# A change to a kernel

A Trainium2 kernel in raw Bass. Each change is traced through the code before it is run; then its result is given, and at the end why.

## The inputs

From the reference program:

~~~python
kernel_name = 'mk_prb_d1_jaxref_r8_7d2ec1'
~~~

The reference program's inputs, by name, type and shape:

~~~text
L0_attn_x: float32 [8, 512, 256]
L0_attn_Wq: float32 [256, 2048]
L0_attn_Wk: float32 [256, 512]
L0_attn_Wv: float32 [256, 512]
L0_attn_Wo: float32 [2048, 256]
L0_ffn_SU_ug: float32 [256]
L0_ffn_SU_dp: float32 [1024]
L0_ffn_Wscale_ug: float32 [2048]
L0_ffn_Wscale_dp: float32 [256]
L0_ffn_W_up: float32 [1024, 256]
L0_ffn_W_gate: float32 [1024, 256]
L0_ffn_W_down: float32 [256, 1024]
~~~

## The kernel

This version passes the check below. Parts that the changes do not touch are left out, as marked.

~~~python
import concourse.bass as bass
from concourse import mybir
from contextlib import ExitStack
def attention_and_ffn_block(
    nc: bass.Bass,
    x: bass.AP,
    wq: bass.AP,
    wk: bass.AP,
    wv: bass.AP,
    wo: bass.AP,
    su_in: bass.AP,
    su_mid: bass.AP,
    scale_gate_up: bass.AP,
    scale_down: bass.AP,
    w_gate_up: bass.AP,
    w_down: bass.AP,
    cos: bass.AP,
    sin: bass.AP,
    hadamard: bass.AP,
    identity: bass.AP,
    out: bass.AP,
):
    fp32 = mybir.dt.float32
    f32r = mybir.dt.float32r
    i8 = mybir.dt.int8
    ALU = mybir.AluOpType
    ACT = mybir.ActivationFunctionType
    AX = mybir.AxisListType
    P = 128
    BATCH, T, C = x.shape
    NH, NKV, D = 32, 8, 64
    HALF = D // 2
    REP = NH // NKV
    CT = C // P
    TT = T // P
    F = w_down.shape[0]
    FT = F // P
    STEPS = NKV * TT
    EPS = 1e-5
    MASKED = -3.0e38
    KV_PER_TILE = P // HALF
    SIDES = NKV // KV_PER_TILE
    ROPE_JOBS = [("k", 0), ("q", 0), ("q", 1), ("q", 2), ("q", 3), ("q", 4), ("k", 1), ("q", 5), ("q", 6), ("q", 7)]
    JOBS = len(ROPE_JOBS)
    K_STACKED = 4 * 16
    Q_STACKED = REP * 2 * 16
    def job(kind, n):
        return ROPE_JOBS.index((kind, n))
    NEXT = 1
    LAST_SLOT = STEPS + 2
    ROPE_SLOTS = {("q", 4, 0): (3, 5), ("k", 1, 0): (7, 9), ("q", 5, 0): (11, 13),
                  ("q", 6, 0): (15, 17), ("q", 7, 0): (19, 21), ("k", 0, NEXT): (29, 31)}
    NORM_SLOT = 24
    WQ_SPLIT_IN_FFN = {1: 2, 2: 3, 3: 4}
    WQ_SPLIT_SLOT = {4: 5, 11: 6, 17: 7}
    WO_SPLIT_SLOT = {2: 0, 3: 1, **{4 * g + 4: g for g in range(2, NKV)}}
    def rope_jobs(b, n, stage):
        return [(kind, m, b + ahead) for (kind, m, ahead), slots in ROPE_SLOTS.items()
                if slots[stage] == n and b + ahead < BATCH]
    def fillers(b, n):
        found = []
        if 0 < n < TT - 1:
            found.append(("v", b, 0, n + 1))
        for part in range(2):
            found += [(kind, row, m, part) for kind, m, row in rope_jobs(b, n, part)]
        if n in (STEPS + 1, STEPS + 2) and b + 1 < BATCH:
            found.append(("q", b + 1, 0, n - STEPS - 1))
        if n >= TT + 3 and n % TT == 3:
            found.append(("wo", b, n // TT - 1, 0))
        if n >= 2 * TT + 1 and n % TT == 1:
            found.append(("wo", b, n // TT - 2, 1))
        if n == NORM_SLOT + 1 and b + 1 < BATCH:
            found += [("x", b + 1, 0, c) for c in range(CT)]
        return found
    HIDDEN_AFTER = {0: [0, 1], 1: [2, 3], 2: [4, 5], 3: [6, 7]}
    USES = [("x", 0, 0, 0), ("x", 0, 0, 1), ("k", 0, 0, 0), ("k", 0, 0, 1), ("q", 0, 0, 0), ("q", 0, 0, 1)]
    for b in range(BATCH):
        for n in range(4):
            for j in HIDDEN_AFTER[n]:
                if n and j == HIDDEN_AFTER[n][0]:
                    USES += [("q", b, n, 0), ("gate", b, j, 0), ("q", b, n, 1), ("up", b, j, 0)]
                else:
                    USES += [("gate", b, j, 0), ("up", b, j, 0)]
                if b and not n:
                    USES.append(("wo", b - 1, NKV - 1, j))
        USES += [("v", b, 0, 0), ("v", b, 0, 1)]
        for n in range(LAST_SLOT + 1):
            USES += fillers(b, n)
    USES += [("wo", BATCH - 1, NKV - 1, part) for part in range(2)]
    TURN = {what: u for u, what in enumerate(USES)}
    assert len(TURN) == len(USES)
    def place(*what):
        return TURN[what] % 2, TURN[what] + 1
    def stacked(b, g, semaphores, each):
        return semaphores[g % 2], (b * (NKV // 2) + g // 2 + 1) * each
    ctx = ExitStack()
    with ctx:
        def sb(name, shape, dt=fp32):
            return ctx.enter_context(nc.sbuf_tensor(name, shape, dt))
        def sem(name):
            return ctx.enter_context(nc.semaphore(name))
        with ExitStack() as prologue:
            wq_stage = prologue.enter_context(nc.sbuf_tensor("wq_stage", [P, 2, 2, CT, 2 * P], fp32))
            wo_stage = prologue.enter_context(nc.sbuf_tensor("wo_stage", [P, 2, 2, REP // 2, C], fp32))
            kv_stage = prologue.enter_context(nc.sbuf_tensor("kv_stage", [P, 2, CT, NKV * D], fp32))
        wq_ring = sb("wq_ring", [P, 2, 2, CT, 2 * P], f32r)
        wo_ring = sb("wo_ring", [P, 2, 2, REP // 2, C], f32r)
        wk_lo = sb("wk_lo", [P, CT, NKV * D], f32r)
        wv_lo = sb("wv_lo", [P, CT, NKV * D], f32r)
        wk_p = [sb("wk_hi", [P, CT, NKV * D], f32r), wk_lo]
        wv_p = [sb("wv_hi", [P, CT, NKV * D], f32r), wv_lo]
        wgu_p = [sb(f"wgu_{s}", [P, CT, 2 * F], f32r) for s in ("hi", "lo")]
        wd_p = [sb(f"wd_{s}", [P, FT, C], f32r) for s in ("hi", "lo")]
        wq_split_d = nc.dram_tensor("wq_split_d", [NKV, P, 2, CT, 2 * P], fp32).ap()
        wo_split_d = nc.dram_tensor("wo_split_d", [NKV, P, 2, REP // 2, C], fp32).ap()
        rope_sb = sb("rope_sb", [P, 2, T])
        ident = sb("ident", [P, P])
        later_key = sb("later_key", [P, REP, P], i8)
        diagonal_key = sb("diagonal_key", [P, REP, P], i8)
        masked = sb("masked", [P, 1])
        su_in_sb = sb("su_in_sb", [P, CT])
        su_mid_sb = sb("su_mid_sb", [P, FT])
        x_in = sb("x_in", [P, TT, C])
        acc = sb("acc", [P, TT, C])
        stats = sb("stats", [P, TT, 6])
        moments = sb("moments", [P, TT, 2])
        spare = sb("spare", [P, 1])
        var_eps = sb("var_eps", [P, TT])
        std = sb("std", [P, TT])
        rstd = sb("rstd", [P, TT])
        xt_p = [sb(f"xt_{s}", [P, CT, T], f32r) for s in ("hi", "lo")]
        v_sb = sb("v_sb", [P, TT, NKV * D])
        prod = sb("prod", [P, 4, T])
        with ExitStack() as prologue:
            gu_stage = prologue.enter_context(nc.sbuf_tensor("gu_stage", [P, CT, 2 * F], fp32))
        v_step = sb("v_step", [P, TT - 1, NKV * D])
        staging_rest = sb("staging_rest", [P, CT * 2 * F - (TT - 1) * NKV * D])
        qy = sb("qy", [P, 2, 2, T])
        q_stack = sb("q_stack", [P, 2, REP // 2, T])
        k_stack = sb("k_stack", [P, 2, T])
        ky = sb("ky", [P, 2, T])
        h_p = [[t[:, n, :] for n in range(2)] for t in (sb("h_hi", [P, 2, T], f32r), sb("h_lo", [P, 2, T], f32r))]
        negmax = sb("negmax", [P, 2, REP])
        rowsum = sb("rowsum", [P, 2, REP])
        rinv = sb("rinv", [P, 2, REP])
        e_sb = sb("e_sb", [P, 2, REP, P])
        pt_sb = sb("pt_sb", [P, 4, REP, P])
        p_cur = sb("p_cur", [P, 4, REP, P])
        scale_d_b = sb("scale_d_b", [P, C])
        had = sb("had", [P, 2, P])
        o_p = [sb(f"o_{s}", [P, REP // 2, T], f32r) for s in ("hi", "lo")]
# ... lines 152 to 159 left out
        S = ctx.enter_context(nc.psum_tensor("S", [P, 2, 2, 2, 2 * P], fp32))
        TR = ctx.enter_context(nc.psum_tensor("TR", [P, REP, P], fp32))
        O = ctx.enter_context(nc.psum_tensor("O", [P, 512], fp32))
        PROJ = ctx.enter_context(nc.psum_tensor("PROJ", [P, 2, 512], fp32))
        S4 = S[:, :, :, :, :].rearrange("p a b h k -> p (a b) (h k)")
        def s_heads(n, which):
            return S[:, n % 2, :, :, which * P:(which + 1) * P].rearrange("p b h k -> p (b h) k")
        ident_in = sem("ident_in")
        consts_in = sem("consts_in")
# ... lines 169 to 233 left out
        def wait_apart(eng, name, semaphore, value):
            eng.wait_ge(semaphore, value)
            eng.sem_inc(waited[name], 1)
        block = ctx.enter_context(nc.Block())
        CONSTS = 5
# ... lines 239 to 241 left out
            def load_wq(b, m):
                u = b * NKV + m
                if u >= 2:
                    row, n = divmod(u - 2, NKV)
                    wait_apart(sp, "sp", prod_done, row * 2 * JOBS + 2 * job("q", n) + 2)
                    if not row:
                        sp.wait_ge(wq_saved[n % 2], 16 * (n // 2 + 1))
                if not b:
                    sp.dma_start(wq_stage[:, m % 2, 1, :, :], tiles(wq[:, m * 2 * P:(m + 1) * 2 * P])
                                 ).then_inc(wq_raw[m % 2], 16)
                else:
                    sp.dma_start(wq_ring[:, m % 2, :, :, :].bitcast(fp32), wq_split_d[m, :, :, :, :]).then_inc(wq_loaded[m % 2], 16)
            def save_wq(m):
                wait_apart(sp, "sp", wq_split, m + 1)
                sp.dma_start(wq_split_d[m, :, :, :, :], wq_ring[:, m % 2, :, :, :].bitcast(fp32)).then_inc(wq_saved[m % 2], 16)
            def load_wo(b, g):
                w = b * NKV + g
                if w >= 2:
                    row, n = divmod(w - 2, NKV)
                    wait_apart(sp, "sp", wo_added, (row + 1) * 2 * NKV + 2 * n + 2)
                    if not row:
                        sp.wait_ge(wo_saved[n % 2], 16 * (n // 2 + 1))
                if not b:
                    sp.dma_start(wo_stage[:, g % 2, 1, :, :], wo[g * 2 * P:(g + 1) * 2 * P, :].rearrange("(m p) c -> p m c", p=P)
                                 ).then_inc(wo_raw[g % 2], 16)
                else:
                    sp.dma_start(wo_ring[:, g % 2, :, :, :].bitcast(fp32), wo_split_d[g, :, :, :, :]).then_inc(wo_loaded[g % 2], 16)
            def save_wo(g):
                wait_apart(sp, "sp", wo_split, g + 1)
                sp.dma_start(wo_split_d[g, :, :, :, :], wo_ring[:, g % 2, :, :, :].bitcast(fp32)).then_inc(wo_saved[g % 2], 16)
# ... lines 272 to 291 left out
                def stack_k(n):
                    side, j = divmod(n, KV_PER_TILE)
                    wait_apart(sp, "sp", rotated, (b * JOBS + job("k", side) + 1) * 2)
                    if n >= 2:
                        wait_apart(sp, "sp", s_ready, b * STEPS + TT * (n - 1))
                    for quad in range(4):
                        sp.dma_start(k_stack[HALF * quad:HALF * (quad + 1), n % 2, :],
                                     ky[HALF * j:HALF * (j + 1), quad % 2, :]).then_inc(k_stacked[n % 2], 16)
                def stack_q(n):
                    wait_apart(sp, "sp", rotated, (b * JOBS + job("q", n) + 1) * 2)
                    if n >= 2:
                        wait_apart(sp, "sp", s_ready, b * STEPS + TT * (n - 1))
                    for r in range(REP):
                        for part in range(2):
                            at = D * (r // 2) + HALF * part
                            sp.dma_start(q_stack[at:at + HALF, n % 2, r % 2, :],
                                         qy[HALF * r:HALF * (r + 1), n % 2, part, :]
                                         ).then_inc(q_stacked[n % 2], 16)
# ... lines 310 to 399 left out
                def normalise(n):
                    wait_apart(pool, "pool", rinv_done, b * STEPS + n + 1)
                    e = e_sb[:, n % 2, :, :]
                    r = rinv[:, n % 2, :].rearrange("p (r o) -> p r o", o=1).to_broadcast([P, REP, P])
                    nc.gpsimd.tensor_tensor(e, e, r, ALU.mult).then_inc(norm_done, 1)
                def mask(n):
                    wait_apart(pool, "pool", t_copied, b * STEPS + n + 1)
                    if n >= 4:
                        pool.wait_ge(pv_done, b * STEPS + n - 3)
                    nc.gpsimd.affine_select(out=p_cur[:, n % 4, :, :], in_=pt_sb[:, n % 4, :, :], compare_op=ALU.is_ge,
                                            fill=0.0, base=0, pattern=[[0, REP], [1, P]],
                                            channel_multiplier=-1).then_inc(p_masked, 1)
                def value_step(i):
                    pool.wait_ge(v_done, b * TT + i + 1)
                    nc.gpsimd.tensor_tensor(v_step[:, i - 1, :], v_sb[:, i, :], v_sb[:, i - 1, :], ALU.subtract
                                            ).then_inc(v_stepped, 1)
# ... lines 416 to 431 left out
        def _(act):
# ... lines 433 to 437 left out
            act.dma_start(rope_sb[:, 1, :], sin).then_inc(consts_in, 16)
            def deviation(row):
                act.wait_ge(var_done, row + 1)
                nc.scalar.activation(std[:, :], var_eps[:, :], ACT.Sqrt).then_inc(std_done, 1)
            def load_table(function):
                nc.scalar.activation(spare[:, :], ident[:, 0:1], function)
            def x_high(row, c):
                bank, filled = place("x", row, 0, c)
                act.wait_ge(proj_ready, filled)
                nc.scalar.activation(xt_p[0][:, c, :], PROJ[:, bank, :], ACT.Copy).then_inc(xt_hi_done, 1)
            def wq_high(m):
                act.wait_ge(wq_raw[m % 2], 16 * (m // 2 + 1))
                nc.scalar.activation(wq_ring[:, m % 2, 0, :, :], wq_stage[:, m % 2, 1, :, :], ACT.Copy, scale=D ** -0.5
                                     ).then_inc(wq_hi_done, 1)
            def wo_high(g):
                act.wait_ge(wo_raw[g % 2], 16 * (g // 2 + 1))
                nc.scalar.activation(wo_ring[:, g % 2, 0, :, :], wo_stage[:, g % 2, 1, :, :], ACT.Copy
                                     ).then_inc(wo_hi_done, 1)
            deviation(0)
            act.wait_ge(wk_in, 16)
            nc.scalar.activation(wk_p[0][:, :, :], kv_stage[:, 0, :, :], ACT.Copy).then_inc(w_hi, 1)
            x_high(0, 0)
            x_high(0, 1)
            wq_high(0)
            for n in range(CT * 4):
                c, k = divmod(n, 4)
                act.wait_ge(fold_scaled, n + 1)
                nc.scalar.activation(wgu_p[0][:, c, k * 512:(k + 1) * 512], folded[:, n % 2, :], ACT.Copy
                                     ).then_inc(fold_hi, 1)
            wq_high(1)
            act.wait_ge(wv_in, 16)
            nc.scalar.activation(wv_p[0][:, :, :], kv_stage[:, 1, :, :], ACT.Copy).then_inc(w_hi, 1)
            def wd_high(n):
                act.wait_ge(wd_scaled, n + 1)
                nc.scalar.activation(wd_p[0][:, 2 * n:2 * n + 2, :], wd_full[:, 2 * n:2 * n + 2, :], ACT.Copy
                                     ).then_inc(wd_hi_done, 1)
            for b in range(BATCH):
                def v_copy(i):
                    bank, filled = place("v", b, 0, i)
                    act.wait_ge(proj_ready, filled)
                    nc.scalar.activation(v_sb[:, i, :], PROJ[:, bank, :], ACT.Copy).then_inc(v_done, 1)
                def silu(j):
                    bank, filled = place("gate", b, j, 0)
                    act.wait_ge(proj_ready, filled)
                    if j >= 1:
                        act.wait_ge(h_done, b * FT + j)
                    nc.scalar.activation(silu_sb, PROJ[:, bank, :], ACT.Silu).then_inc(silu_done, 1)
                def exps(n):
                    act.wait_ge(max_done, b * STEPS + n + 1)
                    for r in range(REP):
                        last = nc.scalar.activation(e_sb[:, n % 2, r, :], s_heads(n, 1)[:, r, :], ACT.Exp,
                                                    bias=negmax[:, n % 2, r:r + 1],
                                                    accum_out=rowsum[:, n % 2, r:r + 1])
                    last.then_inc(exp_done, 1)
                def t_copy(n):
                    act.wait_ge(t_ready, b * STEPS + n + 1)
                    if n >= 4:
                        act.wait_ge(pv_done, b * STEPS + n - 3)
                    nc.scalar.activation(pt_sb[:, n % 4, :, :], TR[:, :, :], ACT.Copy).then_inc(t_copied, 1)
                def o_copy(pair):
                    i = 2 * pair % TT
                    act.wait_ge(pv_done, b * STEPS + 2 * pair + 2)
                    nc.scalar.activation(o_p[0][:, :, i * P:(i + 2) * P],
                                         O[:, :].rearrange("p (m q) -> p m q", m=2), ACT.Copy
                                         ).then_inc(o_copied, 1)
                def h_high(j):
                    act.wait_ge(h_done, b * FT + j + 1)
                    if j >= 2:
                        act.wait_ge(down_done, b * FT + j - 1)
                    nc.scalar.activation(h_p[0][j % 2], h_sb[j % 2], ACT.Copy).then_inc(h_hi_done, 1)
                silu(0)
                silu(1)
                h_high(0)
                if not b:
                    for n in range(FT // 2):
                        wd_high(n)
                for n in range(1, 4):
                    hidden = HIDDEN_AFTER[n]
                    for j in hidden:
                        silu(j)
                        h_high(j - 1)
                    if not b:
                        wq_high(WQ_SPLIT_IN_FFN[n])
                h_high(FT - 1)
                if b + 1 < BATCH:
                    deviation(b + 1)
                load_table(ACT.Exp)
                v_copy(0)
                v_copy(1)
                for n in range(LAST_SLOT + 1):
                    for kind, row, m, part in fillers(b, n):
                        if kind == "v":
                            v_copy(part)
                        elif kind == "x" and part == 0:
                            x_high(row, part)
                    if 2 <= n <= STEPS + 1:
                        t_copy(n - 2)
                    if n < STEPS:
                        exps(n)
                    if n == STEPS - 1 and b + 1 < BATCH:
                        load_table(ACT.Silu)
                    for kind, row, m, part in fillers(b, n):
                        if kind == "x" and part == 1:
                            x_high(row, part)
                    if n >= 4 and n % 2 == 0:
                        o_copy((n - 4) // 2)
                    if not b and n in WQ_SPLIT_SLOT:
                        wq_high(WQ_SPLIT_SLOT[n])
                    if not b and n in WO_SPLIT_SLOT:
                        wo_high(WO_SPLIT_SLOT[n])
        @block.vector
        def _(dve):
            def low(dst, full, high):
                return nc.vector.tensor_tensor(dst, full, high.bitcast(fp32), ALU.subtract)
            def low_scaled(dst, full, high):
                return nc.vector.scalar_tensor_tensor(out=dst, in0=full, scalar=D ** -0.5, in1=high.bitcast(fp32),
                                                      op0=ALU.mult, op1=ALU.subtract)
            dve.sem_inc(wo_added, 2 * NKV)
            def row_stats(row):
                dve.wait_ge(x_loaded, row * 16 + 16)
                for t in range(TT):
                    last = nc.vector.bn_stats(stats[:, t, :], x_in[:, t, :])
                last.then_inc(stats_done, 1)
                wait_apart(dve, "dve", stats_done, row + 1)
                for t in range(TT):
                    last = nc.vector.bn_aggr(moments[:, t, :], stats[:, t, :])
                last.then_inc(moments_done, 1)
                dve.wait_ge(moments_done, row + 1)
                nc.vector.tensor_scalar(var_eps[:, :], moments[:, :, 1], EPS, None, ALU.add).then_inc(var_done, 1)
            def row_rstd(row):
                dve.wait_ge(std_done, row + 1)
                nc.vector.reciprocal(rstd[:, :], std[:, :]).then_inc(rstd_done, 1)
            def row_normalised(row):
                dve.wait_ge(rstd_done, row + 1)
                for t in range(TT):
                    nc.vector.tensor_scalar(xn[:, t, :], x_in[:, t, :], moments[:, t, 0:1], rstd[:, t:t + 1],
                                            ALU.subtract, ALU.mult).then_inc(xn_done, 1)
            def x_low(row, c):
                bank, _ = place("x", row, 0, c)
                dve.wait_ge(xt_hi_done, row * CT + c + 1)
                low(xt_p[1][:, c, :], PROJ[:, bank, :], xt_p[0][:, c, :]).then_inc(xt_done, 1)
            def products(row, kind, n, part):
                j = job(kind, n)
                bank, filled = place(kind, row, n, part)
                if part == 0 and (j or row):
                    dve.wait_ge(rotated, (row * JOBS + j) * 2)
                dve.wait_ge(proj_ready, filled)
                both = PROJ[:, bank, :].rearrange("p (a t) -> p a t", a=1).to_broadcast([P, 2, T])
                nc.vector.tensor_tensor(prod[:, 2 * part:2 * part + 2, :], both, rope_sb[:, :, :], ALU.mult
                                        ).then_inc(prod_done, 1)
            def o_low(row, pair):
                i = 2 * pair % TT
                dve.wait_ge(o_copied, (row * STEPS) // 2 + pair + 1)
                low(o_p[1][:, :, i * P:(i + 2) * P], O[:, :].rearrange("p (m q) -> p m q", m=2),
                    o_p[0][:, :, i * P:(i + 2) * P]).then_inc(o_split, 1)
            def wq_low(m):
                dve.wait_ge(wq_hi_done, m + 1)
                low_scaled(wq_ring[:, m % 2, 1, :, :], wq_stage[:, m % 2, 1, :, :], wq_ring[:, m % 2, 0, :, :]
                           ).then_inc(wq_split, 1)
            def wo_low(g):
                dve.wait_ge(wo_hi_done, g + 1)
                low(wo_ring[:, g % 2, 1, :, :], wo_stage[:, g % 2, 1, :, :], wo_ring[:, g % 2, 0, :, :]
                    ).then_inc(wo_split, 1)
            def wo_add(row, g, part):
                bank, filled = place("wo", row, g, part)
                k = 2 * g + part
                dve.wait_ge(proj_ready, filled)
                if k >= 2:
                    dve.wait_ge(wo_added, (row + 1) * 2 * NKV + k - 1)
                a = acc[:, 2 * part:2 * part + 2, :]
                nc.vector.tensor_tensor(a, PROJ[:, bank, :].rearrange("p (t c) -> p t c", t=2), a, ALU.add
                                        ).then_inc(wo_added, 1)
            row_stats(0)
            row_rstd(0)
            row_normalised(0)
            dve.wait_ge(w_hi, 1)
            low(wk_p[1][:, :, :], kv_stage[:, 0, :, :], wk_p[0][:, :, :]).then_inc(w_lo, 1)
            for c in range(CT):
                x_low(0, c)
            wq_low(0)
            dve.wait_ge(consts_in, CONSTS * 16)
            products(0, "k", 0, 0)
            products(0, "k", 0, 1)
            nc.vector.tensor_scalar(su_in_sb[:, :], su_in_sb[:, :], float(C) ** -0.5, None, ALU.mult).then_inc(su_done, 1)
            nc.vector.tensor_scalar(su_mid_sb[:, :], su_mid_sb[:, :], float(F) ** -0.5, None, ALU.mult).then_inc(su_done, 1)
            dve.wait_ge(su_done, 2)
            dve.wait_ge(scales_in, 3 * 16)
            def fold_weights(n):
                c, k = divmod(n, 4)
                dve.wait_ge(fold_ready, n + 1)
                if n >= 2:
                    dve.wait_ge(fold_lo, n - 1)
                nc.vector.scalar_tensor_tensor(
                    out=folded[:, n % 2, :], in0=S4[:, n % 4, :], scalar=su_in_sb[:, c:c + 1],
                    in1=scale_gu_b[k // 2][:, (k % 2) * 512:(k % 2 + 1) * 512],
                    op0=ALU.mult, op1=ALU.mult).then_inc(fold_scaled, 1)
            fold_weights(0)
            for n in range(CT * 4):
                c, k = divmod(n, 4)
                if n + 1 < CT * 4:
                    fold_weights(n + 1)
                dve.wait_ge(fold_hi, n + 1)
                low(wgu_p[1][:, c, k * 512:(k + 1) * 512], folded[:, n % 2, :],
                    wgu_p[0][:, c, k * 512:(k + 1) * 512]).then_inc(fold_lo, 1)
                if n == 3:
                    products(0, "q", 0, 0)
                    products(0, "q", 0, 1)
            wq_low(1)
            dve.wait_ge(w_hi, 2)
            low(wv_p[1][:, :, :], kv_stage[:, 1, :, :], wv_p[0][:, :, :]).then_inc(w_lo, 1)
            def wd_scale(n):
                dve.wait_ge(fold_ready, CT * 4 + n + 1)
                for k in range(2):
                    last = nc.vector.scalar_tensor_tensor(
                        out=wd_full[:, 2 * n + k, :], in0=S4[:, n, k * C:(k + 1) * C],
                        scalar=su_mid_sb[:, 2 * n + k:2 * n + k + 1], in1=scale_d_b[:, :], op0=ALU.mult, op1=ALU.mult)
                last.then_inc(wd_scaled, 1)
            def wd_low(n):
                dve.wait_ge(wd_hi_done, n + 1)
                low(wd_p[1][:, 2 * n:2 * n + 2, :], wd_full[:, 2 * n:2 * n + 2, :], wd_p[0][:, 2 * n:2 * n + 2, :]
                    ).then_inc(wd_done, 1)
            for b in range(BATCH):
                def hidden(j):
                    bank, filled = place("up", b, j, 0)
                    if j >= 2:
                        dve.wait_ge(h_split, b * FT + j - 1)
                    dve.wait_ge(silu_done, b * FT + j + 1)
                    dve.wait_ge(proj_ready, filled)
                    nc.vector.tensor_tensor(h_sb[j % 2], PROJ[:, bank, :], silu_sb, ALU.mult).then_inc(h_done, 1)
                    if j >= 1:
                        h_low(j - 1)
                def h_low(j):
                    dve.wait_ge(h_hi_done, b * FT + j + 1)
                    low(h_p[1][j % 2], h_sb[j % 2], h_p[0][j % 2]).then_inc(h_split, 1)
                def fold(n):
                    wait_apart(dve, "dve", s_ready, b * STEPS + n + 1)
                    own = s_heads(n, 1)
                    if n % TT:
                        diagonal = S[:, n % 2, :, :, P // 2:P].rearrange("p b h (o k) -> p (b h) o k", o=1
                                                                         ).to_broadcast([P, REP, 2, P // 2])
                        nc.vector.copy_predicated(own.rearrange("p r (a k) -> p r a k", a=2),
                                                  diagonal_key[:, :, :].rearrange("p r (a k) -> p r a k", a=2), diagonal
                                                  ).then_inc(s_folded, 1)
                    else:
                        nothing = masked[:, :].rearrange("p (a k) -> p a k", a=1).to_broadcast([P, REP, P])
                        nc.vector.copy_predicated(own, later_key[:, :, :], nothing).then_inc(s_folded, 1)
                    dve.wait_ge(s_folded, b * STEPS + n + 1)
                    nc.vector.tensor_reduce(negmax[:, n % 2, :], own, axis=AX.X, op=ALU.max, negate=True
                                            ).then_inc(max_done, 1)
                def inverse_sum(n):
                    dve.wait_ge(exp_done, b * STEPS + n + 1)
                    nc.vector.reciprocal(rinv[:, n % 2, :], rowsum[:, n % 2, :]).then_inc(rinv_done, 1)
                for j in HIDDEN_AFTER[0]:
                    hidden(j)
                    if b:
                        if not j:
                            o_low(b - 1, STEPS // 2 - 1)
                        wo_add(b - 1, NKV - 1, j)
                if not b:
                    for n in range(FT // 2):
                        wd_scale(n)
                    for n in range(FT // 2):
                        wd_low(n)
                for n in range(1, 4):
                    products(b, "q", n, 0)
                    products(b, "q", n, 1)
                    js = HIDDEN_AFTER[n]
                    hidden(js[0])
                    for j in js[1:]:
                        hidden(j)
                    if not b:
                        wq_low(WQ_SPLIT_IN_FFN[n])
                h_low(FT - 1)
                if b + 1 < BATCH:
                    row_stats(b + 1)
                dve.wait_ge(down_done, (b + 1) * FT)
                dve.wait_ge(acc_init, b + 1)
                nc.vector.tensor_tensor(acc[:, :, :], S4[:, :, 0:C], acc[:, :, :], ALU.add).then_inc(ffn_added, 1)
                dve.wait_ge(ffn_added, b + 1)
                for n in range(LAST_SLOT + 1):
                    if n < STEPS:
                        fold(n)
                    if 1 <= n <= STEPS:
                        inverse_sum(n - 1)
                    if n >= 5 and n % 2:
                        o_low(b, (n - 5) // 2)
                    if not b and n in WQ_SPLIT_SLOT:
                        wq_low(WQ_SPLIT_SLOT[n])
                    if not b and n in WO_SPLIT_SLOT:
                        wo_low(WO_SPLIT_SLOT[n])
                    if n == 1 and b + 1 < BATCH:
                        row_rstd(b + 1)
                    if n == NORM_SLOT and b + 1 < BATCH:
                        dve.wait_ge(rotated, (b * JOBS + JOBS) * 2)
                        row_normalised(b + 1)
                    for kind, row, m, part in fillers(b, n):
                        if kind == "wo":
                            wo_add(row, m, part)
                        elif kind == "x":
                            x_low(row, part)
                        elif kind != "v":
                            products(row, kind, m, part)
            o_low(BATCH - 1, STEPS // 2 - 1)
            for part in range(2):
                wo_add(BATCH - 1, NKV - 1, part)
        @block.tensor
        def _(pe):
            def three(dst, lhs, rhs, first=True, last=True):
                nc.tensor.matmul(dst, lhs[0], rhs[0], start=first, stop=False)
                nc.tensor.matmul(dst, lhs[0], rhs[1], start=False, stop=False)
                return nc.tensor.matmul(dst, lhs[1], rhs[0], start=False, stop=last)
            def has_read(u):
                what, row, n, part = USES[u]
                if what == "wo":
                    return wo_added, (row + 1) * 2 * NKV + 2 * n + part + 1
                if what == "x":
                    return xt_done, row * CT + part + 1
                if what == "v":
                    return v_done, row * TT + part + 1
                if what == "gate":
                    return silu_done, row * FT + n + 1
                if what == "up":
                    return h_done, row * FT + n + 1
                return prod_done, row * 2 * JOBS + 2 * job(what, n) + part + 1
            def bank(*what):
                u = TURN[what]
                if u >= 2:
                    pe.wait_ge(*has_read(u - 2))
                return PROJ[:, u % 2, :]
            def transposed_x(row, c):
                dst = bank("x", row, 0, c)
                for t in range(TT):
                    pe.wait_ge(xn_done, row * TT + t + 1)
                    last = nc.tensor.transpose(dst[:, t * P:(t + 1) * P], xn[:, t, c * P:(c + 1) * P], ident[:, :])
                last.then_inc(proj_ready, 1)
            def project(row, kind, n, part):
                dst = bank(kind, row, n, part)
                pe.wait_ge(xt_done, row * CT + CT)
                if kind == "q":
                    u = row * NKV + n
                    w, col = [wq_ring[:, n % 2, a, :, :] for a in range(2)], part * P
                    if not row:
                        pe.wait_ge(wq_split, n + 1)
                    else:
                        pe.wait_ge(wq_loaded[n % 2], 16 * ((u - NKV) // 2 + 1))
                else:
                    w, col = wk_p, (2 * n + part) * P
                for c in range(CT):
                    last = three(dst, [a[:, c, col:col + P] for a in w], [a[:, c, :] for a in xt_p],
                                 c == 0, c == CT - 1)
                last.then_inc(proj_ready, 1)
            def project_out(row, g, part):
                dst = bank("wo", row, g, part)
                pe.wait_ge(o_split, (row * STEPS + TT * g) // 2 + part + 1)
                if not row:
                    pe.wait_ge(wo_split, g + 1)
                else:
                    pe.wait_ge(wo_loaded[g % 2], 16 * (((row - 1) * NKV + g) // 2 + 1))
                for t in range(2):
                    for m in range(2):
                        tok = (2 * part + t) * P
                        last = three(dst[:, t * C:(t + 1) * C], [a[:, m, tok:tok + P] for a in o_p],
                                     [wo_ring[:, g % 2, a, m, :] for a in range(2)], m == 0, m == 1)
                last.then_inc(proj_ready, 1)
            pe.wait_ge(ident_in, 16)
            for c in range(CT):
                transposed_x(0, c)
            pe.wait_ge(w_lo, 1)
            for kind in ("k", "q"):
                for part in range(2):
                    project(0, kind, 0, part)
            pe.wait_ge(consts_in, CONSTS * 16)
            pe.wait_ge(gu_in, CT * 16)
            for n in range(CT * 4):
                c, k = divmod(n, 4)
# ... lines 813 to 819 left out
            def down_weights():
                pe.wait_ge(butterfly, 6)
                for n in range(FT // 2):
                    nc.tensor.matmul(S4[:, n, :], had[:, 0, :], wd_stage[1][:, n * 512:(n + 1) * 512],
                                     start=True, stop=True).then_inc(fold_ready, 1)
            for b in range(BATCH):
                def values(i):
                    dst = bank("v", b, 0, i)
                    if not b:
                        pe.wait_ge(w_lo, 2)
                    for c in range(CT):
                        last = three(dst, [a[:, c, i * P:(i + 1) * P] for a in xt_p], [a[:, c, :] for a in wv_p],
                                     c == 0, c == CT - 1)
                    last.then_inc(proj_ready, 1)
                def hidden(name, j):
                    col = (2 * j + (name == "up")) * P
                    dst = bank(name, b, j, 0)
                    for c in range(CT):
                        last = three(dst, [a[:, c, col:col + P] for a in wgu_p], [a[:, c, :] for a in xt_p],
                                     c == 0, c == CT - 1)
                    last.then_inc(proj_ready, 1)
                def down(j):
                    pe.wait_ge(h_split, b * FT + j + 1)
                    if not b and j % 2 == 0:
                        pe.wait_ge(wd_done, j // 2 + 1)
                    for t in range(TT):
                        last = three(S4[:, t, 0:C], [a[j % 2][:, t * P:(t + 1) * P] for a in h_p],
                                     [a[:, j, :] for a in wd_p], j == 0, j == FT - 1)
                    last.then_inc(down_done, 1)
                def scores(n):
                    g, i = divmod(n, TT)
                    if i == 0:
                        pe.wait_ge(*stacked(b, g, q_stacked, Q_STACKED))
                        pe.wait_ge(*stacked(b, g, k_stacked, K_STACKED))
                    if n >= 2:
                        pe.wait_ge(exp_done, b * STEPS + n - 1)
                    HP = P // 2
                    pieces = [(0, 2 * HP, 2 * i, 1), (1, 2 * HP, 2 * i, 2)]
                    if i:
                        pieces = [(0, HP, 2 * i - 2, 2), (1, HP, 2 * i - 1, 3), (0, 2 * HP, 2 * i, 1)]
                    for slot in range(2):
                        for a, col, block, blocks in pieces:
                            for half in range(2):
                                rows = slice(half * D, (half + 1) * D)
                                dst = S[a * HP:(a + 1) * HP, n % 2, half, slot, :].rearrange("p (c k) -> p c k", c=4)
                                at = col // HP
                                step = 2 if blocks == 2 and a == 0 else 1
                                last = nc.tensor.matmul(dst[:, at:at + (blocks - 1) * step + 1:step, :],
                                                        q_stack[rows, g % 2, slot, i * P + a * HP:i * P + (a + 1) * HP],
                                                        k_stack[rows, g % 2, block * HP:(block + blocks) * HP],
                                                        start=True, stop=True)
                    last.then_inc(s_ready, 1)
                def transposes(n):
                    pe.wait_ge(norm_done, b * STEPS + n + 1)
                    if n >= 1:
                        pe.wait_ge(t_copied, b * STEPS + n)
                    for r in range(REP):
                        last = nc.tensor.transpose(TR[:, r, :], e_sb[:, n % 2, r, :], ident[:, :])
                    last.then_inc(t_ready, 1)
                def values_mixed(n):
                    g, i = divmod(n, TT)
                    pe.wait_ge(p_masked, b * STEPS + n + 1)
                    if n < TT:
                        pe.wait_ge(v_done, b * TT + n + 1)
                    if n >= 2 and n % 2 == 0:
                        pe.wait_ge(o_split, (b * STEPS + n) // 2)
                    if 1 <= n < TT:
                        pe.wait_ge(v_stepped, b * (TT - 1) + n)
                    terms = [(v_sb[:, 0, :], p_cur)]
                    if i:
                        terms = [(v_sb[:, i - 1, :], pt_sb), (v_step[:, i - 1, :], p_cur)]
                    for term, (v, p) in enumerate(terms):
                        for odd in range(2):
                            last = nc.tensor.matmul(O[odd * D:(odd + 1) * D, :].rearrange("p (m s q) -> p m s q", m=2, s=2)[:, :, n % 2, :],
                                                    v[:, g * D:(g + 1) * D], p[:, n % 4, odd:REP:2, :],
                                                    start=term == 0, stop=term == len(terms) - 1)
                    last.then_inc(pv_done, 1)
                for n in range(4):
                    for j in HIDDEN_AFTER[n]:
                        alternate = n and j == HIDDEN_AFTER[n][0]
                        for part, name in enumerate(("gate", "up")):
                            if alternate:
                                project(b, "q", n, part)
                            hidden(name, j)
                        if b and not n:
                            project_out(b - 1, NKV - 1, j)
                        if j >= 2:
                            down(j - 2)
                    if not b and not n:
                        down_weights()
                down(FT - 2)
                values(0)
                down(FT - 1)
                values(1)
                pe.wait_ge(ffn_added, b + 1)
                for n in range(LAST_SLOT + 1):
                    if n < STEPS:
                        scores(n)
                    if 2 <= n <= STEPS + 1:
                        transposes(n - 2)
                    for kind, row, m, part in fillers(b, n):
                        if kind == "wo":
                            project_out(row, m, part)
                        elif kind == "x":
                            transposed_x(row, part)
                        elif kind == "v":
                            values(part)
                        else:
                            project(row, kind, m, part)
                    if n >= 4 and n % 2 == 0:
                        values_mixed(n - 4)
                        values_mixed(n - 3)
            for part in range(2):
                project_out(BATCH - 1, NKV - 1, part)
def kernel(**inputs):
    import numpy as np
    import concourse.bacc as bacc
    from concourse.bass_utils import run_bass_kernel_spmd
    a = {k: np.asarray(v) for k, v in inputs.items()}
    NH, NKV, D, T = 32, 8, 64, 512
    C = a["L0_attn_x"].shape[2]
    F = a["L0_ffn_W_down"].shape[1]
    H, REP, FT = D // 2, NH // NKV, F // 128
    wq = a["L0_attn_Wq"].reshape(C, NKV, REP, 2, H).transpose(0, 1, 3, 2, 4).reshape(C, NH * D)
    wk = a["L0_attn_Wk"].reshape(C, NKV // 4, 4, 2, H).transpose(0, 1, 3, 2, 4).reshape(C, NKV * D)
    gate_up = np.stack([a["L0_ffn_W_gate"].reshape(FT, 128, C), a["L0_ffn_W_up"].reshape(FT, 128, C)], axis=1)
    gate_up = gate_up.reshape(2 * F, C).T
    s = a["L0_ffn_Wscale_ug"].reshape(2, FT, 128)
    scale_gate_up = np.stack([s[1], s[0]], axis=1).reshape(2, F)
    f4 = np.float32
    inv_freq = (f4(1.0) / f4(10000.0) ** (np.arange(0, D, 2, dtype=f4) / f4(D))).astype(f4)
    angle = (np.arange(T, dtype=f4)[:, None] * inv_freq[None, :]).astype(f4)
    cos = np.tile(np.cos(angle).astype(f4).T, (4, 1))
    sin = np.tile(np.sin(angle).astype(f4).T, (4, 1))
    had = np.ones((1, 1), f4)
    while had.shape[0] < 128:
        had = np.block([[had, had], [had, -had]])
    named = {
        "x": a["L0_attn_x"], "wq": wq, "wk": wk, "wv": a["L0_attn_Wv"], "wo": a["L0_attn_Wo"],
        "su_in": a["L0_ffn_SU_ug"].reshape(-1, 128).T, "su_mid": a["L0_ffn_SU_dp"].reshape(-1, 128).T, "scale_gate_up": scale_gate_up,
        "scale_down": a["L0_ffn_Wscale_dp"].reshape(1, C), "w_gate_up": gate_up, "w_down": a["L0_ffn_W_down"].T,
        "cos": cos, "sin": sin,
        "hadamard": np.stack([had, -had]), "identity": np.eye(128, dtype=f4),
    }
    nc = bacc.Bacc("TRN2", target_bir_lowering=False, num_devices=1)
    arrays, args = {}, []
    for name, v in named.items():
        v = np.ascontiguousarray(v)
        arrays[name] = v
        args.append(nc.dram_tensor(name, v.shape, mybir.dt.from_np(v.dtype), kind="ExternalInput").ap())
    shape = a["L0_attn_x"].shape
    args.append(nc.dram_tensor("out", shape, mybir.dt.float32, kind="ExternalOutput").ap())
    attention_and_ffn_block(nc, *args)
    r = run_bass_kernel_spmd(nc, [arrays], core_ids=[0])
    return r.results[0]["out"]
~~~

## The check

Each version is built for the chip and then run in the instruction-level simulator with its race detector on. The run must end, and the outputs must be finite and agree with the reference within bounds. A version can fail by a data race, a semaphore race, a deadlock, NaN or inf, wrong values, a read of memory that it has not written, or a refusal by the build. The simulator fills memory that was never written with NaN and refuses most reads of bytes that still belong to an earlier tile. The race detector takes semaphore waits and drains, with what follows from them, as order. Queue order serves between TensorE's matmuls and transposes, except in the row-tile case below; on another engine it does not order a compute instruction's write after an earlier compute instruction's read, whatever the distance. It also counts as data races, when nothing orders them, two engines on one PSUM bank and 32-partition quadrant, reads included; two matmuls from different row tiles of one tiling mode into one bank and quadrant; and two Pool instructions in which different Q7 cores both read or both write the same 16 partitions, the cores being counted from each operand's start partition. A wait on an engine's compute instruction covers its earlier compute instructions. Most reads of SBUF or PSUM bytes last written under another tensor's name are refused, padding included.

## Change 1, to the kernel above

~~~diff
--- before.py
+++ after.py
@@ -48,17 +48,19 @@
         return ROPE_JOBS.index((kind, n))
     NEXT = 1
     LAST_SLOT = STEPS + 2
-    ROPE_SLOTS = {("q", 4, 0): (3, 5), ("k", 1, 0): (7, 9), ("q", 5, 0): (11, 13),
-                  ("q", 6, 0): (15, 17), ("q", 7, 0): (19, 21), ("k", 0, NEXT): (29, 31)}
+    ROPE_SLOTS = {("q", 4, 0): (2, 4), ("k", 1, 0): (6, 8), ("q", 5, 0): (10, 12),
+                  ("q", 6, 0): (14, 16), ("q", 7, 0): (18, 20), ("k", 0, NEXT): (28, 30)}
     NORM_SLOT = 24
     WQ_SPLIT_IN_FFN = {1: 2, 2: 3, 3: 4}
-    WQ_SPLIT_SLOT = {4: 5, 11: 6, 17: 7}
+    WQ_SPLIT_SLOT = {4: 5, 11: 6, 16: 7}
     WO_SPLIT_SLOT = {2: 0, 3: 1, **{4 * g + 4: g for g in range(2, NKV)}}
     def rope_jobs(b, n, stage):
         return [(kind, m, b + ahead) for (kind, m, ahead), slots in ROPE_SLOTS.items()
                 if slots[stage] == n and b + ahead < BATCH]
     def fillers(b, n):
         found = []
+        if n > LAST_SLOT:
+            return found
         if 0 < n < TT - 1:
             found.append(("v", b, 0, n + 1))
         for part in range(2):
@@ -524,23 +526,20 @@
                 load_table(ACT.Exp)
                 v_copy(0)
                 v_copy(1)
-                for n in range(LAST_SLOT + 1):
+                for n in range(LAST_SLOT + 2):
+                    if 2 <= n <= STEPS + 1:
+                        t_copy(n - 2)
                     for kind, row, m, part in fillers(b, n):
                         if kind == "v":
                             v_copy(part)
-                        elif kind == "x" and part == 0:
+                        elif kind == "x":
                             x_high(row, part)
-                    if 2 <= n <= STEPS + 1:
-                        t_copy(n - 2)
                     if n < STEPS:
                         exps(n)
                     if n == STEPS - 1 and b + 1 < BATCH:
                         load_table(ACT.Silu)
-                    for kind, row, m, part in fillers(b, n):
-                        if kind == "x" and part == 1:
-                            x_high(row, part)
-                    if n >= 4 and n % 2 == 0:
-                        o_copy((n - 4) // 2)
+                    if n >= 5 and n % 2:
+                        o_copy((n - 5) // 2)
                     if not b and n in WQ_SPLIT_SLOT:
                         wq_high(WQ_SPLIT_SLOT[n])
                     if not b and n in WO_SPLIT_SLOT:
@@ -714,13 +713,18 @@
                 dve.wait_ge(acc_init, b + 1)
                 nc.vector.tensor_tensor(acc[:, :, :], S4[:, :, 0:C], acc[:, :, :], ALU.add).then_inc(ffn_added, 1)
                 dve.wait_ge(ffn_added, b + 1)
-                for n in range(LAST_SLOT + 1):
-                    if n < STEPS:
-                        fold(n)
-                    if 1 <= n <= STEPS:
+                for n in range(LAST_SLOT + 2):
+                    if n % 2 == 0:
+                        if n < STEPS:
+                            fold(n)
+                        if 1 <= n <= STEPS:
+                            inverse_sum(n - 1)
+                        if n < STEPS:
+                            fold(n + 1)
+                        if n >= 6:
+                            o_low(b, (n - 6) // 2)
+                    elif n < STEPS:
                         inverse_sum(n - 1)
-                    if n >= 5 and n % 2:
-                        o_low(b, (n - 5) // 2)
                     if not b and n in WQ_SPLIT_SLOT:
                         wq_low(WQ_SPLIT_SLOT[n])
                     if not b and n in WO_SPLIT_SLOT:
@@ -912,9 +916,10 @@
                 down(FT - 1)
                 values(1)
                 pe.wait_ge(ffn_added, b + 1)
-                for n in range(LAST_SLOT + 1):
-                    if n < STEPS:
+                for n in range(LAST_SLOT + 2):
+                    if n % 2 == 0 and n < STEPS:
                         scores(n)
+                        scores(n + 1)
                     if 2 <= n <= STEPS + 1:
                         transposes(n - 2)
                     for kind, row, m, part in fillers(b, n):
@@ -926,9 +931,9 @@
                             values(part)
                         else:
                             project(row, kind, m, part)
-                    if n >= 4 and n % 2 == 0:
+                    if n >= 5 and n % 2:
+                        values_mixed(n - 5)
                         values_mixed(n - 4)
-                        values_mixed(n - 3)
             for part in range(2):
                 project_out(BATCH - 1, NKV - 1, part)
 def kernel(**inputs):
~~~

### Trace

**1. Hunks.** C=256 (two x chunks), T=512, TT=4, STEPS=32, LAST_SLOT=34.
- `ROPE_SLOTS` move one slot earlier. `WQ_SPLIT_SLOT` moves 7 from slot 17 to 16. `fillers` is empty at slot 35.
- ACT runs slots 0..35. `t_copy(n-2)` comes first, both `x_high` precede `exps`, and `o_copy((n-5)//2)` runs on odd slots. Touches TR, PROJ, O, o_p.
- DVE on even n runs fold(n), inverse_sum(n-1), fold(n+1), o_low((n-6)//2). On odd n<32 it runs inverse_sum(n-1). Touches S, negmax, rinv, O.
- PE on even n<32 issues scores(n) and scores(n+1). Touches S, s_ready, exp_done.
- PE on odd n≥5 issues values_mixed(n-5) and (n-4). Touches O, pv_done.

**2. Coverage.** Even slots 0..30 give scores and folds 0..31. inverse_sum gives 0,2,..30 on odd slots 1..31 and 1,3,..31 on even slots 2..32. Mixed runs slots 5..35, steps 0..31. o_copy runs slots 5..35, pairs 0..15. o_low runs slots 6..34, pairs 0..14; pair 15 stays in the next batch's head or the tail. Each semaphore keeps its count per batch.

**3. Do paired scores deadlock?** `pe.wait_ge(exp_done, b * STEPS + n - 1)`. In slot 0 neither call has n≥2. In slot 2, scores(2) needs exps(0) and scores(3) needs exps(1). ACT slot 1 is v_copy(2), exps(1); v2 was filled in PE slot 1 and fold(1) ran in DVE slot 0. In slot 16, scores(17) needs exps(15). That follows t_copy(13), whose transposes(13) sits in PE slot 15 and needs inverse_sum(13), DVE slot 14. In slot 30, scores(31) needs exps(29) in ACT slot 29. Each points to an earlier slot.

**4. Can inverse_sum between the folds block?** In DVE slot 16, inverse_sum(15) waits for exps(15), whose fold(15) ran in slot 14. ACT slot 16's t_copy(14) needs normalise(14), hence inverse_sum(14), DVE slot 15. ACT slot 17's t_copy(15) needs inverse_sum(15), DVE slot 16. No cycle.

**5. Double buffers with the look-ahead.** fold(n+1) writes `negmax[:, (n+1)%2]`, last read by exps(n-1). It waits for s_ready of scores(n+1), which waited for exps(n-1): ordered. The same chain protects that S parity from the previous fold and exps. Each parity has two S banks, so scores(17) leaves step 16's banks alone; the two halves use separate banks. e_sb and rowsum: t_copy(n-2) precedes exps(n) and waits for transposes(n-2), after norm_done and rinv_done. rinv: inverse_sum(n) waits for exps(n), so normalise(n-2) is finished. These are semaphore chains, not queue distance.

**6. Does late mixed starve t_copy or mask?** t_copy(m) needs mixed(m-4). ACT slot 6 runs t_copy(4), needing mixed(0), PE slot 5. Slot 7 runs t_copy(5), needing mixed(1), also PE slot 5. Slot 33 runs t_copy(31), needing mixed(27), PE slot 31. Conversely PE slot 5 needs masks 0 and 1, whose t_copies are ACT slots 2 and 3. mask has the same pv_done requirement. Four deep suffices.

**7. O and its readers.** PE slot 7: mixed(2) waits o_split≥1, o_low(0), DVE slot 6. That needs o_copy(0), ACT slot 5, which waits for mixed(0) and (1), PE slot 5. At the end, mixed(30) in PE slot 35 needs o_low(14), DVE slot 34, from o_copy(14), ACT slot 33, after mixed(29), PE slot 33. ACT and DVE never share O unordered: o_low waits o_copied, and the next even mixed waits o_split.

**8. Is o_p overwritten before wo reads it?** wo(g,0) is at PE slot 4g+7 and wo(g,1) at 4g+9. Their o_low calls are in DVE slots 4g+6 and 4g+8, earlier. o_copy(2g+2) rewrites half 0 after pv_done of mixed(4g+5), issued in slot 4g+9 behind both project_outs. o_copy(2g+3) waits on slot 4g+11. The Trainium skill's TensorE page states that matmuls complete in program order, so pv_done covers those reads. wo(7,*) stays in the next batch, waiting for o_split 15 and 16.

**9. PROJ order.** PE and USES share `fillers`; slot 35 adds nothing. Slot 2 fills v3 and q4 part 0. v3 is read by ACT after t_copy(0), whose transpose precedes the fillers on PE. q4 part 0 waits for v2, read in ACT slot 1. Slot 25 is wo(4,1), x0, x1. x1 waits for wo_add(4,1); DVE slot 25 only has inverse_sum(24) before it, using exps(24). So moving x_high(1) ahead of exps(25) makes no cycle. xt_p overwrites wait for proj_ready, covering earlier PE readers. Slot 33 is q0 next then wo(6,1), slot 34 q0 part 1; gate 0 and up 0 wait for reads from DVE slots 33 and 34.

**10. Rope and stacking.** q5 needs wq_low(5), slot 4, before PE 10; q6 has slot 11 before 14; q7 has slot 16 before 18. At DVE slot 16 wq_low(7) still precedes q6 part 1. load_wq(7) waits for prod_done of q5 part 1, DVE slot 12. Group 7 is first scored at slot 28, q7 finished in slot 20. stack waits such as s_ready 16 for group 5 are met in slot 14. k0 next ends in slot 30 before q0's rotated wait in slot 33.

**11. What is left out.** Pool's slot loop and SP's full issue order are absent. wq_high(7) now precedes wo_high(3) in slot 16. Could SP hold load_wq(7) behind save_wo(3)? The printed lines do not show it, and load_wq(7)'s own waits need no wo split. value_step(3) could not precede normalise(0) before either, since v3 already followed transposes(0) on PE.

**12. Batch boundary.** down writes S4 after h_split, behind h_high on ACT, after exps(31). o_copy(15) precedes silu(0) on ACT and needs only PE slot 35. v_sb rewrites wait for proj_ready of values, behind mixed(31). t_copy(0) waits for transposes behind it too. Ordered.

**13. Weighing.** No printed line gives a cycle or unordered pair. The riskiest access is scores(n+1) overwriting S one slot early, closed by its `exp_done` wait; next is o_copy's rewrite of o_p, closed by `pv_done`. The residual risk is the unseen Pool and SP order. The forecast is a pass.

Verdict before the run: it passes the check (chance of passing: 85 in 100).

### Result

The version passed the check. It also gave the right result on a Trainium2 chip.

## Why change 1 passed

A near version deadlocked:

~~~text
DeadlockException: Deadlock detected!
simulate(): machine quiescent with 7 timeline(s) still parked — deadlock:
  Core 0: ACT waits for PE, PE waits for ACT.
  Core 0: ACT is stuck at I-4361 (Activation, kernel.py:500): pv_done (Sem169) is 30 and must be >= 32. PE I-11813 (Matmult, kernel.py:895) would add 1, but comes 17 instructions after I-11795, where PE is stuck; 225 more instructions would add to it.
  Core 0: PE is stuck at I-11795 (EventSemaphore, just before kernel.py:748): silu_done (Sem151) is 8 and must be >= 9. ACT I-4363 (Activation, kernel.py:484) would add 1, but comes 1 instruction after I-4361, where ACT is stuck; 55 more instructions would add to it.
[cut]
~~~

From that version to this one:

~~~diff
--- before.py
+++ after.py
@@ -60,4 +60,6 @@
     def fillers(b, n):
         found = []
+        if n > LAST_SLOT:
+            return found
         if 0 < n < TT - 1:
             found.append(("v", b, 0, n + 1))
~~~

The place most easily broken is the added slot 35, which exists so that `values_mixed(30)` and `values_mixed(31)` can run. Slot 35 also meets `n >= TT + 3 and n % TT == 3`, so without the guard `fillers` yields ("wo", b, 7, 0). On PE the fillers precede the mixed calls.

`USES` collects fillers only up to `LAST_SLOT`. It places wo(0,7,0) in the next batch, right after gate(1,0) and up(1,0). So `bank` waits for the reader of gate(1,0): silu_done ≥ 8 + 1 = 9.

The near version's message shows this. PE has silu_done at 8 and needs 9. ACT is parked on pv_done at 30, needing 32, which matches `o_copy(15)` before `silu(0)` of the next batch. The missing increments come from mixed 30 and 31, behind the PE wait. That ACT is in `o_copy` is likely.

`if n > LAST_SLOT: return found` leaves slot 35 empty, and wo(0,7,0) stays after gate and up of batch 1. The deciding rule comes from the code: a PROJ bank must be requested in `USES` order, or its wait points at work still to come. The shifts of scores, mixed, `o_copy` and `o_low` are kept safe by the `exp_done`, `pv_done`, `o_copied` and `o_split` waits.

The trace in hindsight. The forecast was right. Step 9 decided it with "slot 35 adds nothing", which is the guard's effect. It did not work out what an unguarded slot 35 would add: wo(b,7,0) ahead of mixed 30 and 31.

Recounting the slots, semaphore targets, pairs and banks.

Step 11 rested on the unprinted SP and Pool order. The result settles its doubt over `load_wq(7)` and `save_wo(3)`: no deadlock there. Step 13 named scores(n+1) as the riskiest access; its `exp_done` wait does close it, but the near version failed at the slot-35 filler instead.

To carry over. When a software-pipelined loop gains a trip, evaluate every slot-keyed helper at the new index and compare it with the table that assigns bank turns. An entry issued earlier than its turn can wait on work that sits behind it.
